# A change to a kernel

A Trainium2 kernel in raw Bass. Each change is traced through the code before it is run; then its result is given, and at the end why.

## The inputs

From the reference program:

~~~python
kernel_name = 'mk_adj_preln_d2_adj_r2_aa3cb6'
~~~

The reference program's inputs, by name, type and shape:

~~~text
x: float32 [128, 128, 128]
adj: float32 [128, 128]
L0_gnn_W1: float32 [128, 128]
L0_gnn_b1: float32 [128]
L0_gnn_W2: float32 [128, 128]
L0_gnn_b2: float32 [128]
L1_gnn_Wg0: float32 [128, 128]
L1_gnn_bg0: float32 [128]
L1_gnn_Wg1: float32 [128, 128]
L1_gnn_bg1: float32 [128]
L1_gnn_Wih: float32 [4, 512, 128]
L1_gnn_Whh: float32 [4, 512, 128]
L1_gnn_bih: float32 [4, 512]
L1_gnn_bhh: float32 [4, 512]
~~~

## The kernel

This version passes the check below. Parts that the changes do not touch are left out, as marked.

~~~python
from contextlib import ExitStack
import concourse.bass as bass
from concourse import mybir
F32 = mybir.dt.float32
ALU = mybir.AluOpType
ACT = mybir.ActivationFunctionType
AX_X = mybir.AxisListType.X
N = 128
F = 16
LEAF = 16
LEVELS = 4
SPLITS = [[64], [32, 96], [16, 48, 80, 112]]
LANES = 2 * LEVELS
QR_SWEEPS = 16
DEFLATE = 8.0 * 2.0 ** -24
QR_EPS2 = (2.0 ** -24) ** 2
TINY = 1e-30
REGULAR = 1e-12
REFINES = 3
BATCH, D = 128, 128
GB = 4
STREAMS = 4
ROUNDS = BATCH // (GB * STREAMS)
GW = GB * D
SKIPS = 4
LN_EPS = 1e-5
GATE_I, GATE_F, GATE_G, GATE_O = range(4)
TWIST = N // 2
HALF = GW // 2
GROUPS = BATCH // GB
RING = 8
FIRST = ROUNDS // 2 * STREAMS * GB
CELLS = [(1, 0, 0, N // 2), (1, 0, N // 2, N // 2)] + [(p, j, 0, N // p) for p in range(2, SKIPS + 1) for j in range(p)]
class Tally:
    def __init__(self, sem, base=0):
        self.sem, self.base, self.n = sem, base, 0
    def did(self, ins):
        ins.then_inc(self.sem, 1)
        self.n += 1
        return self.n
    def last(self, eng):
        eng.wait_ge(self.sem, self.base + self.n)
def build(nc, t_in, out):
    with ExitStack() as ctx:
        def sb(name, shape, dt=F32):
            return ctx.enter_context(nc.sbuf_tensor(name, shape, dt))
        def sem(name):
            return ctx.enter_context(nc.semaphore(name))
        banks = [ctx.enter_context(nc.psum_tensor(f"bank{i}", [128, 512], F32)) for i in range(8)]
# ... lines 50 to 55 left out
        grid = sb("grid", [N, F])
        Lap = sb("Lap", [N, N])
        A = sb("A", [N, N])
        uB = sb("uB", [N, 2, N])
        UC = sb("UC", [N, N, 3])
        Um = UC[:, :, 2]
        wB = sb("wB", [N, N])
        sc = sb("sc", [N, 64])
        h_neg = sb("h_neg", [N, 1])
        hB = sb("hB", [N, N])
        eB = sb("eB", [N, N])
        dB = sb("dB", [N, N])
        m = [sb(f"m{i}", [N, N]) for i in range(10)]
        PV = sb("PV", [N, 8 * GW])
        RC = sb("RC", [N, N * LANES])
        BIG = sb("BIG", [N, 8 * GW])
        leaf = sb("leaf", [N, 8 * LEAF + 64])
        half = sb("half", [N, 1])
        leaf3 = sb("leaf3", [N, 10 * LEAF])
        leaf2 = sb("leaf2", [N, 7 * LEAF])
        U = sb("U", [N, N])
        UT = sb("UT", [N, N])
        QT = sb("QT", [N, N])
        cnt = sb("cnt", [N, F])
        XG = sb("XG", [N, F])
        r32 = sb("r32", [N, F])
        r32b = sb("r32b", [N, F])
        D4 = sb("D4", [N, LEVELS, N])
        EV = sb("EV", [N, LEVELS, N])
        wrow = sb("wrow", [N, 6, N])
        V4 = sb("V4", [N, LEVELS, N])
        lam4 = sb("lam4", [N, LEVELS])
        X = sb("X", [N, BATCH, D])
        stats = sb("stats", [N, BATCH, 6])
        ln = sb("ln", [N, 4, BATCH])
        wT = sb("wT", [N, 2, SKIPS, 4 * D])
        adjT = sb("adjT", [N, N])
# ... lines 93 to 102 left out
        X_CHUNKS = 4
# ... lines 104 to 112 left out
        ln_var = sem("ln_var")
        ln_dev = sem("ln_dev")
        ln_done = sem("ln_done")
        eig_done = sem("eig_done")
        def per_stream(name):
            return [sem(f"{name}{i}") for i in range(STREAMS)]
        hid_ready, relu_ready = map(per_stream, ("hid", "relu"))
        out_ready, out_kept, back_ready, x1_ready = map(per_stream, ("o", "ok", "back", "x1"))
        h1_ready, mix_ready, mix_kept, lin_ready, lin_kept = map(per_stream, ("h1", "mix", "mixk", "lin", "link"))
        y_ready, z_ready, z_kept, conv_ready, H_ready = map(per_stream, ("y", "z", "zk", "conv", "H"))
        gates_ready, acts_ready, cell_part, cell_ready = map(per_stream, ("gates", "acts", "cellp", "cell"))
        tanh_ready, hidden_ready, turned_ready, sum_ready = map(per_stream, ("tanh", "hidden", "turned", "sum"))
        stats_done = sem("stats_done")
        PARTS = sum(2 for _, j, _, _ in CELLS if j)
        MIX, LIN, ZED, CONV, CELL = range(5)
        TURN = CELL + len(CELLS)
        ORDER = [(LIN, i) for i in range(STREAMS)]             + [(n, i) for slot in range(ZED, TURN + 1) for pair, n in (((0, 1), slot), ((2, 3), slot - 1))
               for i in pair if n > LIN] + [(TURN + 1, i) for i in range(STREAMS)] + [(TURN, i) for i in (2, 3)]
        NORM_AT = [c for c, (_, j, _, _) in enumerate(CELLS) if j][:GB]
        adj_in = sem("adj_in")
        consts = sem("consts")
        v_ = sem("v_")
        hv = sem("hv")
        x_ready = sem("x_ready")
        xb_ready = sem("xb_ready")
        s_ready = sem("s_ready")
        sg_ready = sem("sg_ready")
        row_ready = sem("row_ready")
        pb_ready = sem("pb_ready")
        sigma_ready = sem("sigma_ready")
        e_ready = sem("e_ready")
        u_ready = sem("u_ready")
        p_ready = sem("p_ready")
        a_ready = sem("a_ready")
        acol_ready = sem("acol_ready")
        leaf_ready = sem("leaf_ready")
        leaf_sign = sem("leaf_sign")
# ... lines 150 to 154 left out
        pool_s = sem("pool_s")
        pool_q = sem("pool_q")
        stv = sem("stv")
        q_in = sem("q_in")
# ... lines 159 to 162 left out
        STEPS = N - 1
        ST, DEN, SGE1, SGE, K3, NHP, PT, R, ACOL = range(10, 19)
        MU = 8
        HUM, HU, HV, HG = range(20, 24)
        def two_sigma(k):
            return sc[:, 24 + k % 2:25 + k % 2]
        def sign(k):
            return sc[:, 26 + k % 2:27 + k % 2]
        def half_x(k):
            return sc[:, 28 + k % 2:29 + k % 2]
        def live(k):
            return slice(k + 1, N)
        def S_(i):
            return sc[:, i:i + 1]
        LP = slice(0, 1)
        d16, e16 = leaf[LP, 0:16], leaf[LP, 16:32]
        am = leaf[LP, 32:48]
        tmp = leaf[LP, 48:64]
        oh = leaf[LP, 64:80]
        runs = [leaf2[LP, 0:32], leaf2[LP, 32:64]]
        pick = leaf2[LP, 64:112].rearrange("p (c f) -> p c f", f=LEAF)
        sg = leaf[LP, 96:160]
        rho, y16, we, we2, lift, ey, c16, gam, ne16, neg16 = (leaf3[LP, c * LEAF:(c + 1) * LEAF] for c in range(10))
        SIG, T0, R_ = (pick[:, c, 0:1] for c in range(3))
        pieces = [BIG[:, c * GW:(c + 1) * GW] for c in range(8)] + [PV[:, c * GW:(c + 1) * GW] for c in range(8)] \
            + [spare[:, c * GW:(c + 1) * GW] for c in range(16)]
        gI, gF, gG, gO, cS, HS, tS, hS = ([pieces[STREAMS * c + i] for i in range(STREAMS)] for c in range(8))
        hs = [ahead[:, i * GW:(i + 1) * GW] for i in range(STREAMS)]
        gate_out = {GATE_I: gI, GATE_G: gG, GATE_F: gF, GATE_O: gO}
        mixS, linS, yS, zS = gF, gG, gO, cS
        z0S = gO
        hT = [BIG[:, (6 + c) * GW:(7 + c) * GW] for c in range(2)]
        ring = [spare[:, (8 + c) * GW:(9 + c) * GW] for c in range(RING)]
        Q1, QH, QA, QU, QI, QV = (ahead[:, c * N:(c + 1) * N] for c in range(6))
        QP = [ahead[:, (6 + c) * N:(7 + c) * N] for c in range(2)]
        QL = [ahead[:, (8 + c) * N:(9 + c) * N] for c in range(2)]
        DOUBLINGS = 6
        diag3 = BIG[:, 5 * GW:5 * GW + 3 * N]
        def squares_done(e):
            return 5 if e == 1 else 2 * e + 2
        def sum_done(e):
            return 2 * e + 5 if e < DOUBLINGS else 2 * DOUBLINGS + 4
        def powers_kept(e):
            return 6 if e == 1 else 3 * e + (2 if e < DOUBLINGS else 1)
        def sum_kept(e):
            return 2 if e == 0 else 3 * e + (6 if e < DOUBLINGS - 1 else 5 if e < DOUBLINGS else 3)
        def batches(v):
            return v.rearrange("p (b t) -> p b t", b=GB)
        def nodes(v):
            return v.rearrange("p (n b) -> p n b", b=GB)
        def window(v, p, j, w0, nw):
            first = w0 * p + j
            return nodes(v)[:, first:first + (nw - 1) * p + 1:p, :]
        bank = [[banks[2 * i + c % 2][:] for c in range(4)] for i in range(STREAMS)]
        def gate(i, q, T):
            return banks[2 * i + (q in (GATE_F, GATE_O))][:, HALF * (q in (GATE_G, GATE_O)):][:, 0:T]
        x_dram = t_in["x"].rearrange("b n d -> n b d")
        out_dram = out.rearrange("b n d -> n b d")
        STAT_LAG = 2
        def stat_at(k):
            return max(0, k - STAT_LAG) + sum(k > 10 * (e + 1) for e in range(BATCH - STEPS + STAT_LAG))
        @block.sync
        def _(sp):
            sp.dma_start(adj[:], t_in["adj"]).then_inc(adj_in, 16)
            for c in range(X_CHUNKS):
                r = slice(c * BATCH // X_CHUNKS, (c + 1) * BATCH // X_CHUNKS)
                sp.dma_start(X[:, r, :], x_dram[:, r, :]).then_inc(x_in[c], 16)
            for c, name in enumerate(("L1_gnn_Wih", "L1_gnn_Whh")):
                for p in range(SKIPS):
                    sp.dma_start(w_nat[:, c, p], t_in[name][p].rearrange("(g u) h -> u g h", g=4)).then_inc(weights_in, 16)
# ... lines 233 to 236 left out
            sp.dma_start(b1[:], t_in["L0_gnn_b1"].rearrange("(d a) -> d a", a=1)).then_inc(weights_in, 16)
            for c, name in enumerate(("L1_gnn_bih", "L1_gnn_bhh")):
                sp.dma_start(bias_nat[:, c, :], t_in[name].rearrange("p (g u) -> (p g) u", g=4)).then_inc(weights_in, 16)
            for g in range(GROUPS):
                if g >= RING:
                    sp.wait_ge(x1_ready[g % STREAMS], (g - RING) // STREAMS + 1)
                sp.dma_start(batches(ring[g % RING]), x_dram[:, g * GB:(g + 1) * GB, :]).then_inc(ring_in[g % RING], 16)
            with nc.sync.Fori(0, ROUNDS) as it:
                for i in range(STREAMS):
# ... lines 246 to 250 left out
        def _(pool):
            p = Tally(consts)
            nc.gpsimd.memset(ones[:], 1.0).then_inc(pool_s, 1)
            pool.wait_ge(pool_s, 1)
            p.did(nc.gpsimd.affine_select(out=ident[:, 0:N], in_=ones[:], compare_op=ALU.is_equal, fill=0.0,
                                          base=0, pattern=[[-1, N]], channel_multiplier=1))
# ... lines 257 to 265 left out
            p.did(nc.gpsimd.memset(sg, 1.0))
            p.did(nc.gpsimd.memset(half[:], 0.5))
            pool.wait_ge(consts, 8)
            pool.wait_ge(leaf_ready, 1)
            S = lambda i, n=1: sg[:, i:i + n]
            PAR, NEG1, HALF, P_, OG = 0, 2, 4, 14, 18
            q = Tally(pool_q)
            def op(ins):
                q.did(ins)
                q.last(pool)
            op(nc.gpsimd.memset(S(NEG1, 2), -1.0))
            op(nc.gpsimd.memset(S(HALF, 2), 0.5))
            op(nc.gpsimd.memset(leaf3[LP, :], 1.0))
            op(nc.gpsimd.memset(neg16, -1.0))
            TT = nc.gpsimd.tensor_tensor
            TS = nc.gpsimd.tensor_scalar
            def go(ins):
                return q.did(ins)
            for k in range(QR_SWEEPS):
                go(TT(y16[:, 0:15], d16[:, 0:15], d16[:, 1:16], ALU.mult))
                op(TS(lift[:, 0:15], e16[:, 0:15], 1.0 / QR_EPS2, None, ALU.mult))
                op(TT(y16[:, 0:15], lift[:, 0:15], y16[:, 0:15], ALU.subtract))
                n_live = go(TS(tmp[:, 0:15], y16[:, 0:15], 0.0, None, ALU.is_gt))
                go(TS(runs[0][:, 0:14], y16[:, 1:15], 0.0, None, ALU.is_le))
                pool.wait_ge(pool_q, n_live)
                op(TT(e16[:, 0:15], e16[:, 0:15], tmp[:, 0:15], ALU.mult))
                for c in range(4):
                    op(TT(runs[(c + 1) % 2][:, 0:LEAF], runs[c % 2][:, 0:LEAF],
                          runs[c % 2][:, 2 ** c:LEAF + 2 ** c], ALU.mult))
                op(TT(oh[:, 0:15], runs[0][:, 0:15], tmp[:, 0:15], ALU.mult))
                for c, v in enumerate((d16[:, 1:16], d16[:, 0:15], e16[:, 0:15])):
                    go(TT(pick[:, c, 0:15], v, oh[:, 0:15], ALU.mult))
                go(TS(ne16, e16, -1.0, None, ALU.mult))
                op(nc.gpsimd.memset(pick[:, :, 15:16], 0.0))
                for w in (8, 4, 2, 1):
                    op(TT(pick[:, :, 0:w], pick[:, :, 0:w], pick[:, :, w:2 * w], ALU.add))
                op(TS(T0, T0, SIG, 0.5, ALU.subtract, ALU.mult))
                n_p = go(TT(S(P_), T0, T0, ALU.mult))
                go(TS(S(OG), T0, 0.0, 2.0, ALU.is_ge, ALU.mult))
                pool.wait_ge(pool_q, n_p)
                op(TS(S(P_), S(P_), R_, TINY, ALU.add, ALU.add))
                op(TT(S(P_), S(P_), S(HALF), ALU.pow))
                op(TS(S(OG), S(OG), 1.0, S(P_), ALU.subtract, ALU.mult))
                op(TT(S(OG), S(OG), T0, ALU.add))
                op(TT(S(OG), S(OG), S(NEG1), ALU.pow))
                op(TT(S(OG), S(OG), R_, ALU.mult))
                op(TT(SIG, SIG, S(OG), ALU.subtract))
                if k == QR_SWEEPS - 1:
                    op(TS(am[:, 0:1], d16[:, 0:1], SIG, 1e-15, ALU.subtract, ALU.add))
                    op(TS(T0, am[:, 0:1], 0.0, -2.0, ALU.is_ge, ALU.mult))
                    break
                op(TS(am, d16, SIG, 1e-15, ALU.subtract, ALU.add))
                n_par = go(TS(T0, am[:, 0:1], 0.0, -2.0, ALU.is_ge, ALU.mult))
                n_rho = go(TT(rho[:, 0:1], am[:, 0:1], neg16[:, 0:1], ALU.pow))
                pool.wait_ge(pool_q, n_par)
                go(TS(S(PAR), T0, 1.0, S(PAR), ALU.add, ALU.mult))
                pool.wait_ge(pool_q, n_rho)
                for i in range(LEAF - 1):
                    op(TS(am[:, i + 1:i + 2], rho[:, i:i + 1], ne16[:, i:i + 1], am[:, i + 1:i + 2],
                          ALU.mult, ALU.add))
                    op(TT(rho[:, i + 1:i + 2], am[:, i + 1:i + 2], neg16[:, 0:1], ALU.pow))
                op(TT(y16, rho, rho, ALU.mult))
                op(TT(we[:, 1:LEAF], y16[:, 1:LEAF], e16[:, 0:LEAF - 1], ALU.mult))
                now, then = we, we2
                for w in (1, 2, 4, 8):
                    n_lift = go(TT(lift[:, w:LEAF], now[:, w:LEAF], y16[:, 0:LEAF - w], ALU.mult))
                    if w < 8:
                        go(TT(then[:, w:LEAF], now[:, w:LEAF], now[:, 0:LEAF - w], ALU.mult))
                        now, then = then, now
                    pool.wait_ge(pool_q, n_lift)
                    op(TT(y16[:, w:LEAF], y16[:, w:LEAF], lift[:, w:LEAF], ALU.add))
                op(TT(ey[:, 0:LEAF], e16, y16, ALU.mult))
                op(TS(c16[:, 1:LEAF], ey[:, 0:LEAF - 1], 1.0, None, ALU.add))
                op(TT(c16[:, 1:LEAF], c16[:, 1:LEAF], neg16[:, 1:LEAF], ALU.pow))
                n_gam = go(TT(gam, c16, am, ALU.mult))
                go(TT(ey[:, 0:LEAF - 1], ey[:, 0:LEAF - 1], c16[:, 1:LEAF], ALU.mult))
                pool.wait_ge(pool_q, n_gam)
                n_lift = go(TT(lift, gam, am, ALU.mult))
                n_shift = go(TT(d16[:, 0:LEAF - 1], d16[:, 1:LEAF], gam[:, 0:LEAF - 1], ALU.add))
                pool.wait_ge(pool_q, n_lift)
                n_lift = go(TT(lift, lift, e16, ALU.add))
                pool.wait_ge(pool_q, n_shift)
                go(TT(d16[:, 0:LEAF - 1], d16[:, 0:LEAF - 1], gam[:, 1:LEAF], ALU.subtract))
                pool.wait_ge(pool_q, n_lift)
                go(TT(e16[:, 0:LEAF - 1], ey[:, 0:LEAF - 1], lift[:, 1:LEAF], ALU.mult))
                op(TT(d16[:, LEAF - 1:LEAF], SIG, gam[:, LEAF - 1:LEAF], ALU.add))
            TS(S(PAR), T0, 1.0, S(PAR), ALU.add, ALU.mult).then_inc(leaf_sign, 1)
            pool.wait_ge(ln_var, 3)
            nc.gpsimd.tensor_tensor(ln[:, 2, FIRST:BATCH], ln[:, 1, FIRST:BATCH],
                                    half[:].to_broadcast([N, BATCH - FIRST]), ALU.pow).then_inc(last_dev, 1)
        @block.scalar
        def _(act):
            act.wait_ge(rs_in, 1)
            nc.scalar.activation(m[5][:], m[4][:], ACT.Sqrt).then_inc(rs_out, 1)
            def x_statistics(b):
                total, lower, at = ln[:, 0, b:b + 1], ln[:, 3, b:b + 1], X[:, b, :]
                if b % (BATCH // X_CHUNKS) == 0:
                    act.wait_ge(x_in[b // (BATCH // X_CHUNKS)], 16)
                nc.scalar.activation(QP[0], at, ACT.Copy, accum_out=total).then_inc(stats_done, 1)
                act.wait_ge(stats_done, 3 * b + 1)
                nc.scalar.activation(lower, total, ACT.Copy, scale=-1.0 / D).then_inc(stats_done, 1)
                act.wait_ge(stats_done, 3 * b + 2)
                nc.scalar.activation(QP[1], at, ACT.Square, bias=lower,
                                     accum_out=ln[:, 1, b:b + 1]).then_inc(stats_done, 1)
            for k in range(STEPS):
# ... lines 371 to 373 left out
                nc.scalar.activation(half_x(k), banks[7][:, 0:1], ACT.Abs, scale=0.5).then_inc(sigma_ready, 1)
                nc.scalar.activation(S_(ST), banks[7][:, 1:2], ACT.Copy, bias=TINY).then_inc(sigma_ready, 1)
                act.wait_ge(a_ready, k + 1)
                nc.scalar.activation(S_(ACOL), A[:, t:t + 1], ACT.Copy, scale=below[:, t:t + 1]).then_inc(acol_ready, 1)
# ... lines 378 to 419 left out
            def turn_norm(g):
                for b in range(GB):
                    at = slice(g * GB + b, g * GB + b + 1)
                    ins = nc.scalar.activation(hs[g % STREAMS][:, b * D:(b + 1) * D], X[:, g * GB + b, :],
                                               ACT.Relu, bias=ln[:, 3, at], scale=ln[:, 2, at])
                ins.then_inc(normed, 1)
            def turn_keep(g):
                act.wait_ge(turned_h, g + 1)
                nc.scalar.activation(hT[g % 2], banks[g % 2][:], ACT.Copy).then_inc(h_kept, 1)
            def first_keep(g):
                act.wait_ge(first_ready, g + 1)
                nc.scalar.activation(X[:, g * GB:(g + 1) * GB, :], batches(banks[4 + g % 2][:]),
                                     ACT.Copy).then_inc(first_kept, 1)
            for g in range(GROUPS + 2):
# ... lines 434 to 441 left out
            def batch(it, i, b):
                return it * (STREAMS * GB) + (i * GB + b)
            def normalize(it, i, b, done):
                at = bass.ds(batch(it, i, b), 1)
                ins = nc.scalar.activation(hs[i][:, b * D:(b + 1) * D], X[:, at, :].rearrange("p b d -> p (b d)"),
                                           ACT.Relu, bias=ln[:, 3, at], scale=ln[:, 2, at])
                if b == GB - 1:
                    ins.then_inc(done[i], 1)
            for it in range(ROUNDS):
                for i in range(STREAMS):
                    act.wait_ge(hid_ready[i], it + 1)
                    nc.scalar.activation(linS[i], bank[i][3 * it % 2], ACT.Relu, bias=b1[:, 0:1]).then_inc(relu_ready[i], 1)
                if it == ROUNDS - 2:
                    act.wait_ge(ln_var, 2)
# ... lines 456 to 461 left out
            def gates(it, c, i, qs):
                p, j, _, nw = CELLS[c]
                T = GB * nw
                for q in qs:
                    if q == GATE_F and j == 0:
                        continue
                    at = (p - 1) * 4 + q
                    last = nc.scalar.activation(gate_out[q][i][:, 0:T], gate(i, q, T),
                                                ACT.Tanh if q == GATE_G else ACT.Sigmoid, bias=bias[:, at:at + 1])
                if q == GATE_F:
                    last.then_inc(acts_ready[i], 1)
            def cell_tanh(it, c, i):
                T = GB * CELLS[c][3]
                act.wait_ge(cell_ready[i], it * len(CELLS) + c + 1)
                nc.scalar.activation(tS[i][:, 0:T], cS[i][:, 0:T], ACT.Tanh).then_inc(tanh_ready[i], 1)
            def second_layer(it, more):
                act.wait_ge(tables, it + 1)
                nc.scalar.activation(act_scratch[:], ln[:, 2, 0:1], ACT.Sigmoid).then_inc(tables, 1)
                waiting = None
                for n, i in ORDER:
                    c = n - CELL
                    if n == LIN:
                        act.wait_ge(lin_kept[i], it + 1)
                        nc.scalar.activation(yS[i], linS[i], ACT.Relu).then_inc(y_ready[i], 1)
                    elif n == CONV:
                        act.wait_ge(conv_ready[i], it + 1)
                        nc.scalar.activation(nodes(HS[i]).rearrange("p n b -> p b n"), batches(bank[i][0]),
                                             ACT.Relu).then_inc(H_ready[i], 1)
                    elif CELL <= n < TURN:
                        act.wait_ge(gates_ready[i], it * len(CELLS) + c + 1)
                        gates(it, c, i, (GATE_I, GATE_G, GATE_F))
                    if waiting:
                        cell_tanh(it, *waiting)
                        waiting = None
                    if CELL <= n < TURN:
                        gates(it, c, i, (GATE_O,))
                        waiting = (c, i)
                        if more and c in NORM_AT:
                            normalize(it + 1, i, NORM_AT.index(c), h1_ready)
            half = ROUNDS // 2 - 1
            with nc.scalar.Fori(0, half) as it:
                second_layer(it, True)
            act.wait_ge(ln_done, 3)
            with nc.scalar.Fori(half, ROUNDS - 1) as it:
                second_layer(it, True)
            second_layer(ROUNDS - 1, False)
        B = [b[:, 0:N] for b in banks]
        M = [x[:] for x in m]
        @block.tensor
        def _(pe):
            n = [0]
            def mms(*jobs):
                n[0] += 1
                pe.wait_ge(to_pe, n[0])
                for j in jobs:
                    if len(j) == 2:
                        last = nc.tensor.transpose(j[0], j[1], ident[:, 0:N])
                    else:
                        last = nc.tensor.matmul(j[0], j[1], j[2], start=True, stop=True)
                last.then_inc(from_pe, 1)
# ... lines 522 to 548 left out
            for e in range(1, DOUBLINGS + 2):
                up, low = (QA, Q1) if e == 1 else (QP[(e - 1) % 2], QL[(e - 1) % 2])
                pe.wait_ge(q_act, powers_kept(e - 1) if e > 1 else 3)
                if e < DOUBLINGS:
                    nc.tensor.matmul(B[3], low, up, start=True, stop=True)
# ... lines 554 to 574 left out
            K = 4 * SKIPS
# ... lines 576 to 585 left out
            def turn(g):
                pe.wait_ge(normed, g + 1)
                if g >= 2:
                    pe.wait_ge(h_kept, g - 1)
                for b in range(GB):
                    last = nc.tensor.transpose(banks[g % 2][:, b * D:(b + 1) * D], hs[g % STREAMS][:, b * D:(b + 1) * D],
                                               ident[:, 0:N])
                last.then_inc(turned_h, 1)
            def first_product(g):
                pe.wait_ge(h_kept, g + 1)
                if g >= 2:
                    pe.wait_ge(first_kept, g - 1)
                for b in range(GB):
                    last = nc.tensor.matmul(banks[4 + g % 2][:, b * D:(b + 1) * D], hT[g % 2][:, b * D:(b + 1) * D], W1[:],
                                            start=True, stop=True)
                last.then_inc(first_ready, 1)
# ... lines 602 to 607 left out
            def also(*jobs):
                for j in jobs:
                    last = nc.tensor.matmul(j[0], j[1], j[2], start=True, stop=True)
                last.then_inc(from_pe, 1)
# ... lines 612 to 616 left out
            for r in range(REFINES):
# ... lines 618 to 622 left out
                if r == REFINES - 1:
                    mms((banks[0][:, 0:3 * N], ones[:], diag3))
                    pe.wait_ge(leaf_sign, 1)
                    also((banks[7][:, 0:1], ones[LP, :], sg[:, 0:1]))
                mms((B[3], UT[:], M[5]))
                also((B[2], M[5], UT[:]))
# ... lines 629 to 631 left out
            for it in range(ROUNDS):
# ... lines 633 to 648 left out
                for i in range(STREAMS):
                    pe.wait_ge(out_kept[i], it + 1)
                    nc.tensor.matmul(bank[i][(3 * it + 2) % 2], UT[:], z0S[i], start=True, stop=True).then_inc(back_ready[i], 1)
            def mix(it, i, later):
                pe.wait_ge(h1_ready[i], it + 1)
                if later:
                    pe.wait_ge(acts_ready[i], it * len(CELLS))
                for b in range(GB):
                    last = nc.tensor.matmul(bank[i][0][:, b * N:(b + 1) * N], hs[i][:, b * D:(b + 1) * D], adjT[:],
                                            start=True, stop=True)
                last.then_inc(mix_ready[i], 1)
            def turn_back(it, i):
                pe.wait_ge(hidden_ready[i], it * len(CELLS) + len(CELLS))
                for b in range(GB):
                    last = nc.tensor.transpose(bank[i][1][:, b * D:(b + 1) * D], nodes(HS[i])[:, :, b],
                                               ident[:, 0:N])
                last.then_inc(turned_ready[i], 1)
            def lin(it, i):
                pe.wait_ge(mix_kept[i], it + 1)
                nc.tensor.matmul(bank[i][2], Wg0[:], mixS[i], start=True, stop=True).then_inc(lin_ready[i], 1)
            def zed(it, i):
                pe.wait_ge(y_ready[i], it + 1)
                for b in range(GB):
                    last = nc.tensor.matmul(bank[i][3][:, b * D:(b + 1) * D], yS[i][:, b * N:(b + 1) * N], Wg1[:],
                                            start=True, stop=True)
                last.then_inc(z_ready[i], 1)
            def conv(it, i):
                pe.wait_ge(z_kept[i], it + 1)
                for b in range(GB):
                    last = nc.tensor.matmul(bank[i][0][:, b * N:(b + 1) * N], zS[i][:, b * D:(b + 1) * D], adjT[:],
                                            start=True, stop=True)
                last.then_inc(conv_ready[i], 1)
            def cell(it, c, i):
                p, j, w0, nw = CELLS[c]
                T = GB * nw
                todo = [q for q in (GATE_I, GATE_G, GATE_F, GATE_O) if j or q != GATE_F]
                xt = window(HS[i], p, j, w0, nw)
                if c == 0:
                    pe.wait_ge(H_ready[i], it + 1)
                elif j == 0:
                    pe.wait_ge(hidden_ready[i], it * len(CELLS) + c)
                else:
                    pe.wait_ge(tanh_ready[i], it * len(CELLS) + c)
                early = [q for q in todo if q in (GATE_I, GATE_F)]
                for q in early:
                    last = nc.tensor.matmul(gate(i, q, T), wT[:, 0, p - 1, q * D:(q + 1) * D], xt,
                                            start=True, stop=(j == 0))
                if j:
                    pe.wait_ge(hidden_ready[i], it * len(CELLS) + c)
                    for q in early:
                        last = nc.tensor.matmul(gate(i, q, T), wT[:, 1, p - 1, q * D:(q + 1) * D],
                                                hS[i][:, 0:T], start=False, stop=True)
                for q in todo:
                    if q in early:
                        continue
                    last = nc.tensor.matmul(gate(i, q, T), wT[:, 0, p - 1, q * D:(q + 1) * D], xt,
                                            start=True, stop=(j == 0))
                    if j:
                        last = nc.tensor.matmul(gate(i, q, T), wT[:, 1, p - 1, q * D:(q + 1) * D],
                                                hS[i][:, 0:T], start=False, stop=True)
                last.then_inc(gates_ready[i], 1)
# ... lines 710 to 729 left out
        def _(dve):
            t = Tally(v_)
            V = nc.vector
            asked, answered = [0], [0]
            def op(ins):
                t.did(ins)
                t.last(dve)
            def ask(ins):
                ins.then_inc(to_pe, 1)
                asked[0] += 1
                answered[0] += 1
                dve.wait_ge(from_pe, answered[0])
            def S(i, n=1):
                return sc[:, i:i + n]
            def total(dst, a, b, alu=ALU.add, junk=None):
                op(V.tensor_tensor_reduce(out=(m[9][:] if junk is None else junk), in0=a, in1=b, scale=1.0, scalar=0.0,
                                          op0=ALU.mult, op1=alu, accum_out=dst))
            I = ident[:, 0:N]
# ... lines 748 to 759 left out
            op(V.tensor_scalar(M[3], M[1], 0.0, None, ALU.is_gt))
            V.tensor_scalar(M[4], M[1], TINY, None, ALU.max).then_inc(rs_in, 1)
            dve.wait_ge(rs_in, 1)
            dve.wait_ge(rs_out, 1)
# ... lines 764 to 780 left out
            def step(ins):
                h.did(ins)
                return h.n
            def householder(k, before):
# ... lines 785 to 797 left out
                dve.wait_ge(sigma_ready, 3 * k + 3)
                V.tensor_scalar(sg, x_t, 0.0, 0.5, ALU.is_ge, ALU.subtract).then_inc(sg_ready, 1)
                n_den = step(V.scalar_tensor_tensor(out=S(DEN), in0=half_x(k), scalar=sigma2, in1=S(ST),
                                                    op0=ALU.mult, op1=ALU.add))
# ... lines 802 to 828 left out
                V.scalar_tensor_tensor(out=x_c, in0=S(HG), scalar=S(K3), in1=S(R),
                                       op0=ALU.mult, op1=ALU.subtract).then_inc(x_ready, 1)
                dve.wait_ge(hv, n_nhp)
                n_a = step(V.scalar_tensor_tensor(out=A[:, live(k)], in0=uk[:, live(k)], scalar=S(NHP), in1=A[:, live(k)],
# ... lines 833 to 835 left out
                following = prepare(k + 1) if k + 1 < STEPS else None
                dve.wait_ge(hv, max(n_a, n_wb))
                V.scalar_tensor_tensor(out=A[:, live(k)], in0=wB[:, live(k)], scalar=S(HU), in1=A[:, live(k)],
                                       op0=ALU.mult, op1=ALU.add).then_inc(a_ready, 1)
                return following
            def prepare(k):
                dve.wait_ge(x_ready, k + 1)
                n_sge1 = step(V.tensor_scalar(S(SGE1), ident[:, N:N + 1], 0.0, 0.5, ALU.is_ge, ALU.subtract))
                step(V.tensor_tensor(UC[:, k, 1:2], ident[:, N:N + 1], below[:, k + 1:k + 2], ALU.mult))
                dve.wait_ge(hv, n_sge1)
                return step(V.tensor_tensor(S(SGE), S(SGE1), ident[:, k + 1:k + 2], ALU.mult))
# ... lines 847 to 856 left out
            op(V.scalar_tensor_tensor(out=S(8), in0=eB[:, LEAF - 1:LEAF], scalar=-1.0, in1=eB[:, LEAF - 1:LEAF],
                                      op0=ALU.mult, op1=ALU.max))
            V.tensor_tensor(d16[:, LEAF - 1:LEAF], d16[:, LEAF - 1:LEAF], sc[LP, 8:9], ALU.subtract).then_inc(leaf_ready, 1)
            for k in range(LEAF, STEPS):
                before = householder(k, before)
            dve.wait_ge(e_ready, STEPS)
            dve.wait_ge(a_ready, N)
            def go(ins):
                return t.did(ins)
            def tell(ins):
                ins.then_inc(to_pe, 1)
                asked[0] += 1
                answered[0] += 1
                return answered[0]
            def also():
                answered[0] += 1
                return answered[0]
            def hear(answer):
                dve.wait_ge(from_pe, answer)
            def told():
                dve.wait_ge(to_pe, asked[0])
# ... lines 878 to 882 left out
            def variance(r):
                st = stats[:].rearrange("p b s -> p s b")[:, :, r]
                mean, var, off = ln[:, 0, r], ln[:, 1, r], ln[:, 3, r]
                op(V.tensor_tensor(mean, st[:, 1, :], st[:, 4, :], ALU.subtract))
                op(V.tensor_tensor(off, mean, mean, ALU.mult))
                op(V.tensor_tensor(var, st[:, 2, :], st[:, 5, :], ALU.add))
                op(V.scalar_tensor_tensor(out=var, in0=off, scalar=D / 4.0, in1=var, op0=ALU.mult, op1=ALU.add))
                op(V.tensor_tensor(mean, st[:, 1, :], st[:, 4, :], ALU.add))
                V.tensor_scalar(var, var, 1.0 / D, LN_EPS, ALU.mult, ALU.add).then_inc(ln_var, 1)
            def inverse(r):
                mean, var, inv, off = (ln[:, c, r] for c in range(4))
                op(V.reciprocal(inv, inv))
                op(V.tensor_tensor(off, inv, inv, ALU.mult))
                op(V.tensor_tensor(off, off, var, ALU.mult))
                op(V.tensor_scalar(off, off, -0.5, 1.5, ALU.mult, ALU.add))
                op(V.tensor_tensor(inv, off, inv, ALU.mult))
                V.scalar_tensor_tensor(out=off, in0=mean, scalar=-0.5, in1=inv, op0=ALU.mult, op1=ALU.mult)\
                    .then_inc(ln_done, 1)
# ... lines 901 to 920 left out
            def pairs(v, l):
                w = N >> l
                return v[:, w - 1:N - 1].rearrange("p (g s) -> p g s", s=w)
# ... lines 924 to 1016 left out
            GAM, ONE, DOWN, UP, ZD, ZU = (BIG[:, c * GW:(c + 1) * GW].rearrange("p (l n) -> p l n", l=LEVELS)
                                          for c in range(6))
            TWO = [slice(0, 2), slice(2, 4)]
            LEAST, NORM, INV = 56, 20, 24
            def twisted(sem):
# ... lines 1022 to 1068 left out
                for l in range(LEVELS):
                    dve.wait_ge(v_, max(n_o[l], n_u[l // 2 * 2]))
                    n_zd[l] = go(V.tensor_tensor_scan(ZD[:, l, :], DOWN[:, l, :], ONE[:, l, :], 0.0, ALU.mult, ALU.add))
                    n_zu[l] = go(V.tensor_tensor_scan(ZU[:, l, ::-1], UP[:, l, ::-1], ONE[:, l, ::-1], 0.0,
# ... lines 1073 to 1089 left out
            CC, ZZ, LINKED, LF, SIGN, LFA, LFB, PARITY, TEST = 44, 47, 37, 50, 54, 55, 40, 36, 38
# ... lines 1091 to 1110 left out
            for r in range(REFINES):
# ... lines 1112 to 1163 left out
                if r == 0:
# ... lines 1165 to 1170 left out
                    for l in (2, 1, 0):
                        op(V.tensor_scalar(S(LF, 2), S(LF, 2), S(CC + l), None, ALU.subtract))
                        op(V.tensor_scalar(S(LF, 2), S(LF, 2), S(ZZ + l), S(CC + l), ALU.mult, ALU.add))
                    go(V.tensor_tensor(S(LFB), S(LF), S(LF + 1), ALU.subtract))
                    op(V.scalar_tensor_tensor(out=S(LFA), in0=S(LF), scalar=-1.0, in1=S(LF + 1),
                                              op0=ALU.add, op1=ALU.add))
                elif final:
                    hear(signs)
                    n_a = go(V.tensor_copy(M[9], banks[0][:, 0:N]))
# ... lines 1180 to 1212 left out
            def group(it, i):
                return bass.ds(it * (STREAMS * GB) + i * GB, GB)
            def statistics(it, i):
                dve.wait_ge(x1_ready[i], it + 1)
                for b in range(GB):
                    at = it * (STREAMS * GB) + i * GB + b
                    V.bn_stats(stats[:, at, :], X[:, at, :]).then_inc(stats_done, 1)
            for it in range(ROUNDS):
                if it == ROUNDS - 2:
                    dve.wait_ge(stats_done, 3 * BATCH + FIRST)
                    variance(slice(0, FIRST))
                elif it == ROUNDS - 1:
                    dve.wait_ge(ln_var, 2)
                    dve.wait_ge(ln_dev, 2)
                    inverse(slice(0, FIRST))
                elif it:
                    statistics(it - 1, 0)
                    statistics(it - 1, 1)
                for i in range(STREAMS):
                    dve.wait_ge(out_ready[i], it + 1)
                    V.tensor_tensor(batches(z0S[i]), batches(bank[i][(3 * it + 1) % 2]),
                                    b2B[:].unsqueeze(1).to_broadcast([N, GB, D]), ALU.add).then_inc(out_kept[i], 1)
                if 0 < it < ROUNDS - 2:
                    statistics(it - 1, 2)
                    statistics(it - 1, 3)
                for i in range(STREAMS):
                    g = it * STREAMS + i
                    dve.wait_ge(back_ready[i], it + 1)
                    dve.wait_ge(ring_in[g % RING], 16 * (g // RING + 1))
                    V.tensor_tensor(X[:, g * GB:(g + 1) * GB, :], batches(ring[g % RING]),
                                    batches(bank[i][(3 * it + 2) % 2]), ALU.add).then_inc(x1_ready[i], 1)
            def cell(it, c, i):
                p, j, _, nw = CELLS[c]
                T = GB * nw
                dve.wait_ge(acts_ready[i], it * len(CELLS) + c + 1)
                if j == 0:
                    V.tensor_tensor(cS[i][:, 0:T], gI[i][:, 0:T], gG[i][:, 0:T], ALU.mult).then_inc(cell_ready[i], 1)
                    return
                parts = it * PARTS + sum(2 for _, jj, _, _ in CELLS[:c] if jj)
                V.tensor_tensor(gI[i][:, 0:T], gI[i][:, 0:T], gG[i][:, 0:T], ALU.mult).then_inc(cell_part[i], 1)
                V.tensor_tensor(gF[i][:, 0:T], gF[i][:, 0:T], cS[i][:, 0:T], ALU.mult).then_inc(cell_part[i], 1)
                dve.wait_ge(cell_part[i], parts + 2)
                V.tensor_tensor(cS[i][:, 0:T], gI[i][:, 0:T], gF[i][:, 0:T], ALU.add).then_inc(cell_ready[i], 1)
            def hidden(it, c, i):
                p, j, w0, nw = CELLS[c]
                T = GB * nw
                dve.wait_ge(tanh_ready[i], it * len(CELLS) + c + 1)
                if j < p - 1:
                    V.tensor_tensor(hS[i][:, 0:T], gO[i][:, 0:T], tS[i][:, 0:T], ALU.mult).then_inc(hidden_ready[i], 1)
                else:
                    V.tensor_tensor(window(HS[i], p, j, w0, nw), nodes(gO[i][:, 0:T]), nodes(tS[i][:, 0:T]),
                                    ALU.mult).then_inc(hidden_ready[i], 1)
            def keep_mix(it, i):
                dve.wait_ge(mix_ready[i], it + 1)
                V.tensor_copy(mixS[i], bank[i][0]).then_inc(mix_kept[i], 1)
            def residual(it, i):
                dve.wait_ge(turned_ready[i], it + 1)
                V.tensor_tensor(X[:, group(it, i), :], X[:, group(it, i), :], batches(bank[i][1]),
                                ALU.add).then_inc(sum_ready[i], 1)
            def last_statistics(n, i):
                late = {CELL + 3: 3, CELL + 5: 2, CELL + 6: 1}
                if n in late:
                    statistics(ROUNDS - late[n], i)
                elif (n, i) == (CELL + 8, 3):
                    dve.wait_ge(stats_done, 4 * BATCH)
                    variance(slice(FIRST, BATCH))
                elif (n, i) == (CELL + 10, 3):
                    dve.wait_ge(ln_var, 3)
                    dve.wait_ge(last_dev, 1)
                    inverse(slice(FIRST, BATCH))
            def second_layer(it, more, extra=None):
                waiting = None
                for n, i in ORDER:
                    if n == LIN:
                        dve.wait_ge(lin_ready[i], it + 1)
                        V.tensor_tensor(batches(linS[i]), batches(bank[i][2]),
                                        G0[:].unsqueeze(1).to_broadcast([N, GB, N]), ALU.add).then_inc(lin_kept[i], 1)
                    elif n == ZED:
                        dve.wait_ge(z_ready[i], it + 1)
                        V.tensor_tensor(batches(zS[i]), batches(bank[i][3]),
                                        bg1B[:].unsqueeze(1).to_broadcast([N, GB, D]), ALU.add).then_inc(z_kept[i], 1)
                    elif CELL <= n < TURN:
                        cell(it, n - CELL, i)
                    elif n == TURN:
                        residual(it, i)
                    elif n > TURN and more:
                        keep_mix(it + 1, i)
                    if waiting:
                        hidden(it, *waiting)
                        waiting = None
                    if CELL <= n < TURN:
                        waiting = (n - CELL, i)
                    if extra:
                        extra(n, i)
            for i in range(STREAMS):
                keep_mix(0, i)
            second_layer(0, True, last_statistics)
            with V.Fori(1, ROUNDS - 1) as it:
                second_layer(it, True)
            second_layer(ROUNDS - 1, False)
_INS = ['x', 'adj', 'L0_gnn_W1', 'L0_gnn_b1', 'L0_gnn_W2', 'L0_gnn_b2', 'L1_gnn_Wg0', 'L1_gnn_bg0', 'L1_gnn_Wg1',
        'L1_gnn_bg1', 'L1_gnn_Wih', 'L1_gnn_Whh', 'L1_gnn_bih', 'L1_gnn_bhh']
_OUTS = [((BATCH, N, D), 'float32')]
def kernel(**inputs):
# ... lines 1317 to 1322 left out
    for name in _INS:
        a = _np.ascontiguousarray(inputs[name])
        arrays[f"in_{name}"] = a
        args[name] = nc.dram_tensor(f"in_{name}", a.shape, _mybir.dt.from_np(a.dtype), kind="ExternalInput").ap()
    o = nc.dram_tensor("out_0", _OUTS[0][0], F32, kind="ExternalOutput").ap()
# ... lines 1328 to 1331 left out
~~~

## The check

Each version is built for the chip and then run in the instruction-level simulator with its race detector on. The run must end, and the outputs must be finite and agree with the reference within bounds. A version can fail by a data race, a semaphore race, a deadlock, NaN or inf, wrong values, a read of memory that it has not written, or a refusal by the build. The simulator fills memory that was never written with NaN and refuses most reads of bytes that still belong to an earlier tile.

## Change 1, to the kernel above

~~~diff
--- before.py
+++ after.py
@@ -71,7 +71,7 @@
         BIG = sb("BIG", [N, 8 * GW])
         leaf = sb("leaf", [N, 8 * LEAF + 64])
         half = sb("half", [N, 1])
-        leaf3 = sb("leaf3", [N, 10 * LEAF])
+        leaf3 = sb("leaf3", [N, 17 * LEAF])
         leaf2 = sb("leaf2", [N, 7 * LEAF])
         U = sb("U", [N, N])
         UT = sb("UT", [N, N])
@@ -128,7 +128,7 @@
         TURN = CELL + len(CELLS)
         ORDER = [(LIN, i) for i in range(STREAMS)]             + [(n, i) for slot in range(ZED, TURN + 1) for pair, n in (((0, 1), slot), ((2, 3), slot - 1))
                for i in pair if n > LIN] + [(TURN + 1, i) for i in range(STREAMS)] + [(TURN, i) for i in (2, 3)]
-        NORM_AT = [c for c, (_, j, _, _) in enumerate(CELLS) if j][:GB]
+        NORM_AT = [c for c, (p, j, _, _) in enumerate(CELLS) if p > 2 and j][:GB]
         adj_in = sem("adj_in")
         consts = sem("consts")
         v_ = sem("v_")
@@ -182,7 +182,10 @@
         runs = [leaf2[LP, 0:32], leaf2[LP, 32:64]]
         pick = leaf2[LP, 64:112].rearrange("p (c f) -> p c f", f=LEAF)
         sg = leaf[LP, 96:160]
-        rho, y16, we, we2, lift, ey, c16, gam, ne16, neg16 = (leaf3[LP, c * LEAF:(c + 1) * LEAF] for c in range(10))
+        y16, tail, span2, span4, span8, gam, ne16, neg16, prod, ratio, gain = \
+            (leaf3[LP, c * LEAF:(c + 1) * LEAF] for c in range(11))
+        det, fresh, length, shrink, lift = (leaf3[LP, 11 * LEAF + c * (LEAF + 1):11 * LEAF + (c + 1) * (LEAF + 1)]
+                                            for c in range(5))
         SIG, T0, R_ = (pick[:, c, 0:1] for c in range(3))
         pieces = [BIG[:, c * GW:(c + 1) * GW] for c in range(8)] + [PV[:, c * GW:(c + 1) * GW] for c in range(8)] \
             + [spare[:, c * GW:(c + 1) * GW] for c in range(16)]
@@ -281,6 +284,20 @@
             TS = nc.gpsimd.tensor_scalar
             def go(ins):
                 return q.did(ins)
+            SQ, SE = pick[:, 1, 0:1], pick[:, 2, 0:1]
+            go(TS(pick[:, 0, :], d16, 1.0 / LEAF, None, ALU.mult))
+            go(TT(pick[:, 1, :], d16, d16, ALU.mult))
+            op(TS(pick[:, 2, :], e16, 2.0 / LEAF, None, ALU.mult))
+            for w in (8, 4, 2, 1):
+                op(TT(pick[:, :, 0:w], pick[:, :, 0:w], pick[:, :, w:2 * w], ALU.add))
+            go(TT(SIG, SIG, SIG, ALU.mult))
+            op(TS(SQ, SQ, 1.0 / LEAF, SE, ALU.mult, ALU.add))
+            op(TS(SIG, SIG, 1.0 / 64 - 1.0, SQ, ALU.mult, ALU.add))
+            op(TS(SIG, SIG, 1e-12, None, ALU.add))
+            op(TT(SQ, SIG, neg16[:, 0:1], ALU.pow))
+            op(TT(SE, SQ, S(HALF), ALU.pow))
+            go(TS(e16, e16, SQ, 1.0, ALU.mult, ALU.mult))
+            op(TS(d16, d16, SE, 1.0, ALU.mult, ALU.mult))
             for k in range(QR_SWEEPS):
                 go(TT(y16[:, 0:15], d16[:, 0:15], d16[:, 1:16], ALU.mult))
                 op(TS(lift[:, 0:15], e16[:, 0:15], 1.0 / QR_EPS2, None, ALU.mult))
@@ -311,43 +328,53 @@
                 op(TT(S(OG), S(OG), R_, ALU.mult))
                 op(TT(SIG, SIG, S(OG), ALU.subtract))
                 if k == QR_SWEEPS - 1:
-                    op(TS(am[:, 0:1], d16[:, 0:1], SIG, 1e-15, ALU.subtract, ALU.add))
+                    op(TT(am[:, 0:1], d16[:, 0:1], SIG, ALU.subtract))
                     op(TS(T0, am[:, 0:1], 0.0, -2.0, ALU.is_ge, ALU.mult))
                     break
-                op(TS(am, d16, SIG, 1e-15, ALU.subtract, ALU.add))
+                n_am = go(TS(am, d16, SIG, 1.0, ALU.subtract, ALU.mult))
+                go(TT(det[:, 1:2], d16[:, 0:1], SIG, ALU.subtract))
+                go(TT(span2[:, 1:LEAF], e16[:, 1:LEAF], e16[:, 0:LEAF - 1], ALU.mult))
+                n_tail = go(TS(tail[:, 1:2], ne16[:, 0:1], 1.0, None, ALU.mult))
+                pool.wait_ge(pool_q, n_am)
                 n_par = go(TS(T0, am[:, 0:1], 0.0, -2.0, ALU.is_ge, ALU.mult))
-                n_rho = go(TT(rho[:, 0:1], am[:, 0:1], neg16[:, 0:1], ALU.pow))
-                pool.wait_ge(pool_q, n_par)
-                go(TS(S(PAR), T0, 1.0, S(PAR), ALU.add, ALU.mult))
-                pool.wait_ge(pool_q, n_rho)
-                for i in range(LEAF - 1):
-                    op(TS(am[:, i + 1:i + 2], rho[:, i:i + 1], ne16[:, i:i + 1], am[:, i + 1:i + 2],
-                          ALU.mult, ALU.add))
-                    op(TT(rho[:, i + 1:i + 2], am[:, i + 1:i + 2], neg16[:, 0:1], ALU.pow))
-                op(TT(y16, rho, rho, ALU.mult))
-                op(TT(we[:, 1:LEAF], y16[:, 1:LEAF], e16[:, 0:LEAF - 1], ALU.mult))
-                now, then = we, we2
-                for w in (1, 2, 4, 8):
-                    n_lift = go(TT(lift[:, w:LEAF], now[:, w:LEAF], y16[:, 0:LEAF - w], ALU.mult))
-                    if w < 8:
-                        go(TT(then[:, w:LEAF], now[:, w:LEAF], now[:, 0:LEAF - w], ALU.mult))
-                        now, then = then, now
-                    pool.wait_ge(pool_q, n_lift)
-                    op(TT(y16[:, w:LEAF], y16[:, w:LEAF], lift[:, w:LEAF], ALU.add))
-                op(TT(ey[:, 0:LEAF], e16, y16, ALU.mult))
-                op(TS(c16[:, 1:LEAF], ey[:, 0:LEAF - 1], 1.0, None, ALU.add))
-                op(TT(c16[:, 1:LEAF], c16[:, 1:LEAF], neg16[:, 1:LEAF], ALU.pow))
-                n_gam = go(TT(gam, c16, am, ALU.mult))
-                go(TT(ey[:, 0:LEAF - 1], ey[:, 0:LEAF - 1], c16[:, 1:LEAF], ALU.mult))
+                pool.wait_ge(pool_q, n_tail)
+                for i in range(1, LEAF):
+                    n_det = go(TS(det[:, i + 1:i + 2], det[:, i:i + 1], am[:, i:i + 1], tail[:, i:i + 1],
+                                  ALU.mult, ALU.add))
+                    if i < LEAF - 1:
+                        n_tail = go(TT(tail[:, i + 1:i + 2], det[:, i:i + 1], ne16[:, i:i + 1], ALU.mult))
+                    if i == 2:
+                        go(TS(S(PAR), T0, 1.0, S(PAR), ALU.add, ALU.mult))
+                    if i == 3:
+                        go(TT(span4[:, 3:LEAF], span2[:, 3:LEAF], span2[:, 1:LEAF - 2], ALU.mult))
+                    if i == 5:
+                        go(TT(span8[:, 7:LEAF], span4[:, 7:LEAF], span4[:, 3:LEAF - 4], ALU.mult))
+                    pool.wait_ge(pool_q, max(n_det, n_tail))
+                n_len = go(TT(fresh[:, 1:], det[:, 1:], det[:, 1:], ALU.mult))
+                go(TT(prod, det[:, 0:LEAF], det[:, 1:], ALU.mult))
+                pool.wait_ge(pool_q, n_len)
+                now = fresh
+                for w, span in ((1, e16), (2, span2), (4, span4), (8, span8)):
+                    n_lift = go(TT(lift[:, w:], now[:, 0:LEAF + 1 - w], span[:, w - 1:LEAF], ALU.mult))
+                    if w == 1:
+                        go(TS(length, fresh, TINY, None, ALU.add))
+                        now = length
+                        pool.wait_ge(pool_q, n_lift + 1)
+                    else:
+                        pool.wait_ge(pool_q, n_lift)
+                    n_len = go(TT(length[:, w:], length[:, w:], lift[:, w:], ALU.add))
+                    pool.wait_ge(pool_q, n_len)
+                go(TT(shrink[:, 1:LEAF], length[:, 1:LEAF], neg16[:, 1:LEAF], ALU.pow))
+                op(TT(ratio[:, 0:LEAF - 1], e16[:, 0:LEAF - 1], length[:, 0:LEAF - 1], ALU.mult))
+                n_gam = go(TT(gam, prod, shrink[:, 0:LEAF], ALU.mult))
+                n_ratio = go(TT(ratio[:, 0:LEAF - 1], ratio[:, 0:LEAF - 1], shrink[:, 1:LEAF], ALU.mult))
+                n_gain = go(TT(gain[:, 0:LEAF - 1], length[:, 2:], shrink[:, 1:LEAF], ALU.mult))
                 pool.wait_ge(pool_q, n_gam)
-                n_lift = go(TT(lift, gam, am, ALU.mult))
                 n_shift = go(TT(d16[:, 0:LEAF - 1], d16[:, 1:LEAF], gam[:, 0:LEAF - 1], ALU.add))
-                pool.wait_ge(pool_q, n_lift)
-                n_lift = go(TT(lift, lift, e16, ALU.add))
+                pool.wait_ge(pool_q, n_gain)
+                go(TT(e16[:, 0:LEAF - 1], ratio[:, 0:LEAF - 1], gain[:, 0:LEAF - 1], ALU.mult))
                 pool.wait_ge(pool_q, n_shift)
                 go(TT(d16[:, 0:LEAF - 1], d16[:, 0:LEAF - 1], gam[:, 1:LEAF], ALU.subtract))
-                pool.wait_ge(pool_q, n_lift)
-                go(TT(e16[:, 0:LEAF - 1], ey[:, 0:LEAF - 1], lift[:, 1:LEAF], ALU.mult))
                 op(TT(d16[:, LEAF - 1:LEAF], SIG, gam[:, LEAF - 1:LEAF], ALU.add))
             TS(S(PAR), T0, 1.0, S(PAR), ALU.add, ALU.mult).then_inc(leaf_sign, 1)
             pool.wait_ge(ln_var, 3)
@@ -483,10 +510,6 @@
                     if n == LIN:
                         act.wait_ge(lin_kept[i], it + 1)
                         nc.scalar.activation(yS[i], linS[i], ACT.Relu).then_inc(y_ready[i], 1)
-                    elif n == CONV:
-                        act.wait_ge(conv_ready[i], it + 1)
-                        nc.scalar.activation(nodes(HS[i]).rearrange("p n b -> p b n"), batches(bank[i][0]),
-                                             ACT.Relu).then_inc(H_ready[i], 1)
                     elif CELL <= n < TURN:
                         act.wait_ge(gates_ready[i], it * len(CELLS) + c + 1)
                         gates(it, c, i, (GATE_I, GATE_G, GATE_F))
@@ -1291,6 +1314,10 @@
                         dve.wait_ge(z_ready[i], it + 1)
                         V.tensor_tensor(batches(zS[i]), batches(bank[i][3]),
                                         bg1B[:].unsqueeze(1).to_broadcast([N, GB, D]), ALU.add).then_inc(z_kept[i], 1)
+                    elif n == CONV:
+                        dve.wait_ge(conv_ready[i], it + 1)
+                        V.tensor_scalar(nodes(HS[i]).rearrange("p n b -> p b n"), batches(bank[i][0]), 0.0, None,
+                                        ALU.max).then_inc(H_ready[i], 1)
                     elif CELL <= n < TURN:
                         cell(it, n - CELL, i)
                     elif n == TURN:
~~~

### Trace

1. The hunks, in order.
 - `leaf3` grows from 160 to 272 floats per partition (448 bytes more).
 - `NORM_AT` takes only cells with `p > 2 and j`.
 - The `leaf3` names become eleven 16-wide slices and five 17-wide slices.
 - New pool prologue: scales `d16` and `e16`, using `pick` (leaf2) as scratch.
 - QR sweep body: the pivot chain is replaced by determinants `det`, lengths, `gam`, and new `d16` and `e16`, ordered on `pool_q`.
 - The CONV relu leaves ACT.
 - The CONV relu appears on DVE: reads `bank[i][0]`, writes `HS[i]`, waits `conv_ready`, increments `H_ready`.

2. Layout. The five wide slices start at 11*16 = 176 and end at 176+5*17 = 261, below 272. No names overlap. `op(nc.gpsimd.memset(leaf3[LP, :], 1.0))` covers all 272, and `neg16` (112..127) is then set to -1. Growth is 448 bytes, small.

3. `NORM_AT`. `CELLS` has 2 entries for p=1, then (2,0),(2,1),(3,0),(3,1),(3,2),(4,0)..(4,3): 11 in all. The old list was [3,5,6,8]; the new one is [5,6,8,9]. It has four entries, so b runs 0..3 and `done[i]` still rises once per round. Is `hs[i]` overwritten under a reader? Its reader is `mix(it, i)`, and ACT's `lin_kept[i]` wait follows mix, keep_mix, lin. Does `mix(it+1)` still get its data? It waits `h1_ready[i] >= it+2`, met at cell 9, before cell 10 and before `mix` at TURN+1. ACT's `ln_done` wait is unchanged; the first loop normalizes rounds 1..3 (batches below FIRST = 64). Closed.

4. Prologue operands. `pick[:, c, :]` is [1,16], filled from `d16`/`e16` after `leaf_ready`; `e16[15]` was already read as data by the old `lift + e16`. Two `go`s are followed by an `op`, whose wait covers all three counts. The tree 8,4,2,1 uses `op`. SIG = mean, SQ = sum of squares, SE = 2*sum(e)/16. `go` squares SIG, `op` forms SQ/16+SE and waits for both; then SIG = mean square - 63/64 mean². That is variance plus mean²/64, plus 1e-12. Can it be negative by rounding? The 1/64 margin is far above fp32 rounding, so the powers are finite. The last `op` waits for both scalings. A pointer scalar beside an immediate already occurs in `TS(S(P_), S(P_), R_, TINY, ...)`.

5. Do SQ and SE collide with `T0` and `R_`, the same bytes? The sweep rewrites all of `pick` before reading them, and all prologue reads are waited. Closed.

6. Sweep start. `am`, `det[1]`, `span2[1:16]`, `tail[1]` are issued as n..n+3. The wait for n_am precedes the `T0` write (n+4), and n_tail covers `det[1]`. All read SIG, `d16`, `e16`, `ne16`, each completed by an earlier `op`. The Trainium skill says GpSimd's queue is strict FIFO but does not make consecutive Pool instructions a barrier between cores. Here everything lies on partition 0, hence one core, and the reads carry waits anyway.

7. The `det` loop. i=1: `det[2] = det[1]*am[1]+tail[1]`, `tail[2] = det[1]*ne16[1]`, then both are waited. i=2: `PAR` reads `T0`, whose count n+4 lies below those waited at i=1. i=3: `span4[3:16]` = 13 elements of `span2[3:16]` and `span2[1:14]`. i=5: `span8[7:16]` = 9 elements; `span4` was issued at i=3 and the i=4 wait has a higher count. i=15: `det[16]` only, and the stale n_tail is below n_det. `det[0]` stays 1 from the memset. Two pointer scalars of fp32 are as in the removed line.

8. Lengths. `fresh[0]` is 1 from the memset; `fresh[1:17]` is written and waited. w=1: `lift[1:17] = fresh[0:16]*e16`, `length = fresh+TINY`, and the wait for n_lift+1 names exactly that second instruction. w=2: 15 by `span2[1:16]`; w=4: 13 by `span4[3:16]`; w=8: 9 by `span8[7:16]`. Every shape matches. Each rewrite of `lift` follows a wait on its reader, n_len. This is prefix doubling of det_j² times products of e.

9. Tail of a sweep. `shrink[1:16]` and `ratio` end in an `op`, which also covers `prod`. `shrink[0]` is the memset 1, right because length[0] is 1 up to TINY. `gam` = det_i det_{i+1}/length_i. `ratio` and `gain` are awaited by n_gain before `e16` is written; n_shift precedes the subtraction; the final `op` waits for everything, so the next sweep starts clean. The update e_i*len_i*len_{i+2}/len_{i+1}² reads `gain` from `length[2:17]`, 15 elements.

10. Inf or NaN? Diagonal entries after scaling are at most about 8, so det is about 8^16 = 3e14 and its square 1e29, inside fp32. `length` is at least about 1e-30, so `shrink` is at most 1e30; `ratio` stays near or below 1. With no live coupling SIG is 0 by the kept lines. Closed.

11. Wrong values? The scaling is positive, so signs and deflation tests are preserved. The visible product of this block is `sg[:, 0:1]`, a parity of signs. If det² falls near TINY, `gam` is damped; an exact zero merely rotates deflated values, but a partial damping could mix two. That needs det near 1e-15 with unit scale, and only a sign reads it. This is a residual risk, not a finding.

12. CONV on DVE: legality. Input is `batches(bank[i][0])`, [128,4,128] fp32 in PSUM; output is `HS[i]` viewed as [128,4,128] with stride 4 in SBUF. A single PSUM input on VectorE is allowed; 0.0 with max is relu.

13. Ordering of the new write. Earlier readers of `HS[i]` are PE's `cell` and `turn_back`, which precede `mix` and `conv` of the next round on PE; matmuls complete in order, so `conv_ready[i] >= it+1` covers them. Readers after it: `cell` c=0 waits `H_ready[i]` before reading `xt` and before writing banks 2i and 2i+1. Thus the bank read is finished before PE reuses it. DVE's own `hidden` writes HS only after gates of that stream. ACT lost its `conv_ready` wait, but its gate writes wait `gates_ready`, which PE raises later than conv; `yS` (gO) and `zS` (cS) readers are covered by that.

14. Deadlock? At (CONV,0) DVE needs PE's conv, which needs `z_kept[0]`, given at (ZED,0). At (CONV,2) DVE waits before running `hidden(it, 0, 1)`. Could PE's conv for stream 2 need that hidden? Its tanh was formerly issued by ACT only after ACT's own `conv_ready[2]` wait, so a dependence would have hung the old kernel. ACT now does `cell_tanh` without that wait, which only helps. PE's driving loop is left out; its `conv` needs only `z_kept`. Each of `conv_ready` and `H_ready` has one waiter and one incrementer.

15. Weighing. No unordered access, shape error or cycle was found. The riskiest new access is DVE's write of `HS[i]` with its bank read, closed by `dve.wait_ge(conv_ready[i], it + 1)` and PE's `H_ready` wait. The remaining doubt is numerical, in the TINY floor of the leaf lengths. Forecast: it passes.

Verdict before the run: it passes the check (chance of passing: 82 in 100).

### Result

The version passed the check. It also gave the right result on a Trainium2 chip.

## Why change 1 passed

A near version failed with a data race:

~~~text
RaceCondition: Single-core race (core 0)
READ(leaf2) without proper synchronization with prior op WRITE(leaf2) which is Pool instruction #68, but this READ is only synchronized with Pool instructions through #67.
Prior Instruction I-303 :  PL TensorScalarPtr wait:S[pool_q]>=50 out=[dt.float32@leaf2_set+80:[[112, 1], [1, 1]]] in=[dt.float32@leaf_set+32:[[192, 1], [1, 1]], 0, -2] op0=AluOpType.is_ge reverse0=False op1=AluOpType.mult reverse1=False apply_transpose=False is_tensor_scalar_addr=False is_scalar_tensor_tensor=False is_tensor_tensor_scan=False negate_second_output=False  update:S[pool_q]++1
[cut]
~~~

From that version to this one:

~~~diff
--- before.py
+++ after.py
@@ -344,9 +344,9 @@
                     if i < LEAF - 1:
                         n_tail = go(TT(tail[:, i + 1:i + 2], det[:, i:i + 1], ne16[:, i:i + 1], ALU.mult))
-                    if i == 1:
+                    if i == 2:
                         go(TS(S(PAR), T0, 1.0, S(PAR), ALU.add, ALU.mult))
-                    if i == 2:
+                    if i == 3:
                         go(TT(span4[:, 3:LEAF], span2[:, 3:LEAF], span2[:, 1:LEAF - 2], ALU.mult))
-                    if i == 4:
+                    if i == 5:
                         go(TT(span8[:, 7:LEAF], span4[:, 7:LEAF], span4[:, 3:LEAF - 4], ALU.mult))
                     pool.wait_ge(pool_q, max(n_det, n_tail))
~~~

It holds by the order of counts on `pool_q`. Counting `q` from the start, `n_am` is 50, then `det[1]` 51, `span2` 52, `tail[1]` 53, and the `T0` write 54. The loop begins after `pool.wait_ge(pool_q, n_tail)`, which is 53 and does not cover `T0`. At i=1 come `det` 55 and `tail` 56; the wait `pool.wait_ge(pool_q, max(n_det, n_tail))` is for 56, so `if i == 2:` lets `PAR` read `T0` with 54 complete.

The near version had `if i == 1:`, placing that read behind 53 only. Its message fits: the writer waits `S[pool_q]>=50` and writes `leaf2_set+80`, which is `pick[:, 1, 0:1]`, that is `T0`. Pool instruction #68 is count 54, and #67 is `tail[1]`, 53. The reader is cut, but it must be `PAR`: between the waits for 53 and for 56 no other Pool instruction reads `leaf2`.

`span4` was covered at the old place too, since `span2` is 52, and so was `span8`: `span4`, issued at i=2, is count 60, and the wait at i=3 is for 62. The original kernel protected `PAR` by `pool.wait_ge(pool_q, n_par)`, which the change removed.

The deciding rule, that in this chain, with no drain in it, a Pool read needs a wait reaching its writer's count, comes from the message. The GPSIMD page's hazard concerns different cores; here all is partition 0. The near version's effect on a chip: not run.

The trace in hindsight. The forecast was right. Step 7 decided it: "`T0`, whose count n+4 lies below those waited at i=1" recounts to 54 against a wait for 56. Step 6 gave the `T0` write as n+4 but did not say that the wait for `n_tail`, n+3, leaves it uncovered. One clause is doubtful: step 13 says that `turn_back` precedes the next round's `mix` on PE, but the printed `ORDER` puts `(TURN + 1, i)` before `(TURN, i)` for streams 2 and 3, so the clause is false there if PE's loop, which is left out, follows `ORDER`. The step's conclusion needs only that `turn_back` precedes the next round's `conv`. Step 14 rested on PE's driving loop, which is left out, and met that by arguing from the old ACT order. Steps 10 and 11 were estimates about magnitudes and the `TINY` floor; the passing run and the right result on the chip settle them for the inputs tested only. Step 15 named the `HS[i]` write as riskiest, while the near version broke at `T0`, which step 7 had closed.

To carry over. When a Pool chain is interleaved with side work and an explicit wait is dropped, count the semaphore for each side read and check that the last wait issued before it reaches its writer's count.
